# A change to a kernel

A Trainium2 kernel in raw Bass. Each change is traced through the code before it is run; then its result is given, and at the end why.

## The inputs

From the reference program:

~~~python
kernel_name = 'mk_seq_postln_d1_jaxref_r8_549e9b'
_drawn_inputs = setup_inputs
def setup_inputs(seed: int=0):
    np.random.seed(seed)
    _w = jnp.asarray
    def _L0_attn_setup():
        import jax, jax.numpy as jnp
        import numpy as np
        HEAD_NUM = 16
        NEG_BIG = 1000000.0
        key = jax.random.key(seed)
        ks = jax.random.split(key, 5)
        E = 128
        B, S = (1, 512)
        x = jax.random.normal(ks[0], (B, S, E), dtype=jnp.float32)
        W1 = jax.random.normal(ks[1], (E, 3 * E), dtype=jnp.float32) * (1.0 / np.sqrt(E))
        b1 = jax.random.normal(ks[2], (3 * E,), dtype=jnp.float32) * 0.02
        Wp = jax.random.normal(ks[3], (E, E), dtype=jnp.float32) * (1.0 / np.sqrt(E))
        bp = jax.random.normal(ks[4], (E,), dtype=jnp.float32) * 0.02
        return {'x': x, 'W1': W1, 'b1': b1, 'Wp': Wp, 'bp': bp}
    _L0_attn_in = _L0_attn_setup()
    def _L0_ffn_setup():
        import jax, jax.numpy as jnp
        import numpy as np
        DIM = 128
        def _reference_tuple_inner(x, W_r, W_k, W_v, mu_r, mu_k):
            B, T, C = x.shape
            x_prev = jnp.concatenate([jnp.zeros((B, 1, C), x.dtype), x[:, :-1, :]], axis=1)
            xr = mu_r * x + (1.0 - mu_r) * x_prev
            xk = mu_k * x + (1.0 - mu_k) * x_prev
            r = jax.nn.sigmoid(jnp.einsum('btc,dc->btd', xr, W_r))
            k = jnp.einsum('btc,dc->btd', xk, W_k)
            k_act = jnp.square(jax.nn.relu(k))
            out = r * jnp.einsum('btc,dc->btd', k_act, W_v)
            new_state = x[:, -1, :]
            return (out, new_state)
        key = jax.random.key(seed)
        ks = jax.random.split(key, 6)
        B, T, C = (8, 256, DIM)
        x = jax.random.normal(ks[0], (B, T, C), dtype=jnp.float32)
        s = 1.0 / np.sqrt(C)
        W_r = jax.random.uniform(ks[1], (C, C), jnp.float32, -s, s)
        W_k = jax.random.uniform(ks[2], (C, C), jnp.float32, -s, s)
        W_v = jax.random.uniform(ks[3], (C, C), jnp.float32, -s, s)
        mu_r = jax.random.uniform(ks[4], (C,), jnp.float32)
        mu_k = jax.random.uniform(ks[5], (C,), jnp.float32)
        return {'x': x, 'W_r': W_r, 'W_k': W_k, 'W_v': W_v, 'mu_r': mu_r, 'mu_k': mu_k}
    _L0_ffn_in = _L0_ffn_setup()
    _d = {'L0_attn_x': _L0_attn_in['x'], 'L0_attn_W1': _L0_attn_in['W1'], 'L0_attn_b1': _L0_attn_in['b1'], 'L0_attn_Wp': _L0_attn_in['Wp'], 'L0_attn_bp': _L0_attn_in['bp'], 'L0_ffn_W_r': _L0_ffn_in['W_r'], 'L0_ffn_W_k': _L0_ffn_in['W_k'], 'L0_ffn_W_v': _L0_ffn_in['W_v'], 'L0_ffn_mu_r': _L0_ffn_in['mu_r'], 'L0_ffn_mu_k': _L0_ffn_in['mu_k']}
    _x0 = _d['L0_attn_x']
    _d['L0_attn_x'] = jax.random.normal(jax.random.fold_in(jax.random.key(seed), 1), (16, 512, 128), dtype=_x0.dtype)
    del _x0
    return _d
def setup_inputs(seed=0):
    import zlib
    import numpy as np
    out = dict(_drawn_inputs(seed))
    spreads = {}
    factors = {'L0_attn_b1': 3.065, 'L0_attn_bp': 2.784, 'L0_ffn_W_r': 3.182, 'L0_ffn_mu_r': 6.298}
    for name, (base, spread) in spreads.items():
        noise = np.random.default_rng([zlib.crc32(name.encode()), seed]).standard_normal(out[name].shape)
        drawn = base * np.exp(spread * noise) if base else spread * noise
        out[name] = jnp.asarray(drawn.astype(out[name].dtype))
    for name, factor in factors.items():
        out[name] = (out[name] * factor).astype(out[name].dtype)
    return out
~~~

## The kernel

This version passes the check below. Parts that the changes do not touch are left out, as marked.

~~~python
from contextlib import ExitStack
import concourse.bass as bass
from concourse import mybir
F32 = mybir.dt.float32
BF16 = mybir.dt.bfloat16
ACT = mybir.ActivationFunctionType
ALU = mybir.AluOpType
AX_X = mybir.AxisListType.X
P = 128
BATCH, SEQ, E = 16, 512, 128
HEADS, DH = 16, 8
PAIRS = HEADS // 2
BLK = 128
SQUARE = 32
SQUARES = SEQ // SQUARE
HROWS = 64
QBLK = 64
NQBLK = SEQ // QBLK
TT = SEQ // P
CHUNKS = 5
GROUPS = 2 * CHUNKS
BANKS = 3
QUARTET = 4
TERMS = 6 * DH
MROWS = 2
PARTS = 3
SLOTS = 6
COPIES = ((0, PARTS), (PARTS, 2), (PARTS + 2, 1))
MAXIMA = QUARTET * NQBLK
COLUMNS = 5
LOADED = 16 * 2 * 2
EPS = 1e-5
MASKED = -1e30
SCALE = DH ** -0.5
C_IDENT, C_DUP, C_MASK, C_END = 0, 128, 256, 320
OFFSET = {"X": 3, "A": 2, "S": 1, "T": 0, "D": -1, "E": -2, "F": -3}
FIRST_STEP, LAST_STEP = -2, 17
SPARE_USES = {
    ("A", "q"): (0, 0), ("A", "k"): (1, 0),
    ("S", "v0"): (6, 0), ("S", "v1"): (9, 0),
    ("D", "project"): (4, 0), ("D", "hT"): (7, 0),
    ("E", "key"): (2, 0), ("E", "gate"): (3, 0), ("E", "value"): (5, 0),
}
LATE = ("T", "D", "E", "F")
EARLY_OPS = (("k", 0),)
LEAD = 0
OUTPUTS_FIRST = (CHUNKS + 3,)
def bank(n):
    return n % BANKS
def bank_free(n):
    return n - BANKS + 1
def active(stage, b):
    return 0 <= b + OFFSET[stage] < BATCH
def before(stage, b):
    return min(max(b + OFFSET[stage], 0), BATCH)
def late(b, g):
    t = GROUPS * b + g + LEAD
    return t // GROUPS, t % GROUPS
FINISHED = {("project", BATCH - 1), ("hT", BATCH - 1), ("key", BATCH - 1), ("gate", BATCH - 1), ("value", BATCH - 1),
            ("key", BATCH - 2), ("gate", BATCH - 2), ("value", BATCH - 2)}
MOVED = {}
def spare_bank(use, n):
    return 1 if (use, n) in EARLY_OPS else 0
def spare_order():
    order = {}
    for b in range(FIRST_STEP, LAST_STEP + 1):
        for g in range(GROUPS):
            for place in range(2):
                due = [(stage, use, frame) for (stage, use), at in SPARE_USES.items()
                       for frame, fg in [late(b, g) if stage in LATE else (b, g)]
                       if MOVED.get((use, before(stage, frame)), at) == (fg, place) and active(stage, frame)]
                assert len(due) <= 1, due
                order[b, g, place] = [(stage, use, before(stage, frame)) for stage, use, frame in due
                                      if (use, before(stage, frame)) not in FINISHED]
    return order
ORDER = spare_order()
def shifted(b, g, by):
    at = GROUPS * b + g + by
    return at // GROUPS, at % GROUPS
def spare_counts():
    counts, used = {}, {}
    for uses in ORDER.values():
        for _, use, n in uses:
            k = spare_bank(use, n)
            counts[use, n] = used.get(k, 0)
            used[k] = counts[use, n] + 1
    return counts
COUNTS = spare_counts()
def exp_chunk(c, i):
    if c == CHUNKS - 1:
        return [(i - i % 2 + j, i % 2, 2, SEQ // 2 * j, SEQ // 2) for j in range(2)]
    head = (c // 2 + i) % 2
    if c % 2 == 0:
        return [(i, head, 0, 0, SEQ)]
    return [(i, head, 1, 0, SEQ - BLK), (i, head, 3, SEQ - BLK, BLK)]
def max_chunk(c):
    wide = SEQ - QBLK * c
    if c in (0, CHUNKS - 1):
        return [(NQBLK - 1 - c, 0, wide)]
    return [(NQBLK - 1 - c, 0, wide), (c - 1, wide, SEQ - wide)]
def half_of(i, hh):
    return hh ^ (i % 2)
def block_program(nc, x, xT_in, W1, columns, Wp, bp, Wff, consts, out):
    with ExitStack() as ctx:
        def sb(name, shape, dt=F32):
            return ctx.enter_context(nc.sbuf_tensor(name, shape, dt))
        def ps(name, shape):
            return ctx.enter_context(nc.psum_tensor(name, shape, F32))
        def sem(name):
            return ctx.enter_context(nc.semaphore(name))
        cst = sb("cst", [P, C_END])
        ident = cst[:, C_IDENT:C_IDENT + P]
        dup = sb("dup", [P, P], BF16)
        qmask = sb("qmask", [P, 2, QBLK], BF16)
        w1p = sb("w1p", [E, 3, E])
        wffT = sb("wffT", [E, 3, E])
# ... lines 117 to 124 left out
        half_power = sb("half_power", [P, TT])
        xT = sb("xT", [P, BANKS, SEQ])
        qk_rest = sb("qk_rest", [P, 2, SEQ])
        qk_parts = sb("qk_parts", [P, 2 * (SLOTS - 1), SEQ], BF16)
# ... lines 129 to 165 left out
        last_result = sb("last_result", [P, TT, E])
        tps = ps("tps", [P, BANKS, SEQ])
        sps = ps("sps", [P, BANKS, SEQ])
        ops = ps("ops", [P, SEQ])
        spare = ps("spare", [P, SEQ])
        d_parts = nc.dram_tensor("d_parts", (2, 2, 2, PAIRS, DH, SLOTS, SEQ), BF16, kind="Internal").ap()
        d_max = nc.dram_tensor("d_max", (2, MROWS, 2, MAXIMA, QBLK), BF16, kind="Internal").ap()
# ... lines 173 to 179 left out
        setup_pe = sem("setup_pe")
        setup_act = sem("setup_act")
        setup_dve = sem("setup_dve")
        armed = sem("armed")
# ... lines 184 to 188 left out
        qk_high = sem("qk_high")
        qk_middle = sem("qk_middle")
        first_out = [sem("first_out0"), sem("first_out1")]
        parts_out = sem("parts_out")
        ops_in = [sem("ops_in0"), sem("ops_in1")]
        s_done = sem("s_done")
        s_reduced = sem("s_reduced")
        max_turned = sem("max_turned")
        max_high = sem("max_high")
        max_split = sem("max_split")
        max_out = sem("max_out")
        max_in = [sem("max_in0"), sem("max_in1")]
        t_done = sem("t_done")
        exp_done = sem("exp_done")
        masked = sem("masked")
        pv_done = sem("pv_done")
        o_copied = sem("o_copied")
        turned_done = sem("turned_done")
        inv_done = sem("inv_done")
        attn_done = sem("attn_done")
        attnT_done = sem("attnT_done")
        xbias_done = sem("xbias_done")
        stats_done = sem("stats_done")
        moments_done = sem("moments_done")
        vareps_done = sem("vareps_done")
        rstd_done = sem("rstd_done")
        h_done = sem("h_done")
        step_done = sem("step_done")
        scaled_done = sem("scaled_done")
        mixed_done = sem("mixed_done")
        ksq_done = sem("ksq_done")
        z_done = sem("z_done")
        stats2_done = sem("stats2_done")
        moments2_done = sem("moments2_done")
        vareps2_done = sem("vareps2_done")
        rstd2_done = sem("rstd2_done")
        product2_done = sem("product2_done")
        shift2_done = sem("shift2_done")
        result_done = sem("result_done")
        stored = sem("stored")
        finish = {name: sem("finish_" + name) for name in (
            "project", "y", "stats", "moments", "rstd", "h", "hT", "hT_copied", "step", "mix_k", "mix_r", "key", "relu",
            "ksq", "gate", "gate_copied", "value", "gated", "z", "stats2", "moments2", "rstd2", "result")}
        key_written = sem("key_written")
        key_copied = sem("key_copied")
        gate_written = sem("gate_written")
        gate_copied = sem("gate_copied")
        value_written = sem("value_written")
        gated_done = sem("gated_done")
        def wait(eng, semaphore, value):
            if value > 0:
                eng.wait_ge(semaphore, value)
        def is_written(eng, use, n, taken=None):
            if 0 <= n < BATCH and spare_bank(use, n) != taken:
                eng.wait_ge(spare_written[spare_bank(use, n)], COUNTS[use, n] + 1)
        def is_read(eng, use, n, taken=None):
            if 0 <= n < BATCH and spare_bank(use, n) != taken:
                eng.wait_ge(spare_read[spare_bank(use, n)], COUNTS[use, n] + 1)
        def part(i, t):
            return qk_parts[:, t if i == 0 else 2 * PARTS - 1 - t, :]
        spares = [spare, ops]
        def run_steps(step):
            for b in range(FIRST_STEP, LAST_STEP + 1):
                step(b)
        block = ctx.enter_context(nc.Block())
        LAST = BATCH - 1
        HALF = SEQ // 2
        first_banks = [spare, sps[:, 1]]
        gate_banks = [tps[:, 0], tps[:, 1]]
        value_banks = [tps[:, 2], sps[:, 2]]
        def tiles_of(half):
            return range(2 * half, 2 * half + 2)
        def load_operand(queue, par, half, qk_i, hh):
            prs = slice(QUARTET * half, QUARTET * half + QUARTET)
            r = HROWS * hh
            queue.dma_start((qop, kop)[qk_i][r:r + TERMS, par, prs, :],
                            d_parts[par, qk_i, hh, prs].rearrange("p d s n -> (d s) p n")).then_inc(ops_in[half], 16)
        def parts_apart(w):
            apart = SLOTS - w
            return qk_parts[:, 0:2 * apart].rearrange("r (k t) n -> r k t n", k=2)[:, :, 0:w]
        @block.sync
        def _(sp):
            sp.dma_start(xT[:, 0], xT_in[0]).then_inc(xT_loaded[0], 16)
            sp.dma_start(cst[:], consts).then_inc(consts_in, 16)
            sp.dma_start(wp[:], Wp).then_inc(weights_in, 16)
            sp.dma_start(bp_row[:], bp.rearrange("(o n) -> o n", o=1)).then_inc(weights_in, 16)
            sp.dma_start(wffT[:], Wff).then_inc(weights_in, 16)
            def load_max(par, half, count):
                wait(sp, max_split, count + 1)
                for hh in range(2):
                    for part in range(2):
                        r = HROWS * hh + SQUARE * part
                        sp.dma_start(d_max[half, :, hh, :, SQUARE * part:SQUARE * part + SQUARE].rearrange("i r q -> r i q"),
                                     max_parts[r:r + SQUARE]).then_inc(max_out, 16)
                wait(sp, max_out, 64 * (count + 1))
                for hh in range(2):
                    r = HROWS * hh + TERMS
                    for odd in range(2):
                        sp.dma_start(qop[r:r + MROWS, par, QUARTET * half + odd:QUARTET * half + QUARTET:2, :],
                                     d_max[half, :, half_of(odd, hh)].rearrange(
                                         "i (p o a) q -> o i p (a q)", o=2, a=NQBLK)[odd])\
                            .then_inc(max_in[half], 16)
            def step(b):
                par, other = b % 2, 1 - b % 2
                if active("D", b):
                    wait(sp, xbias_done, before("D", b))
                    sp.dma_start(xres[:], x[b + OFFSET["D"]].rearrange("(t p) e -> p t e", p=P)).then_inc(xres_in, 16)
                if active("S", b):
                    wait(sp, parts_out, 48 * before("S", b))
                    wait(sp, t_done, 4 * GROUPS * before("T", b))
                    wait(sp, s_done, 4 * GROUPS * before("S", b))
                    for hh in range(2):
                        load_operand(sp, other, 1, 0, hh)
                        load_operand(sp, other, 1, 1, hh)
                if active("T", b):
                    load_max(par, 1, 2 * before("T", b) + 1)
                if active("X", b):
                    n = before("X", b)
                    is_written(sp, "v1", n - BANKS)
                    sp.dma_start(xT[:, n % BANKS], xT_in[b + OFFSET["X"]]).then_inc(xT_loaded[n % BANKS], 16)
                if active("A", b) and before("A", b) == 0:
                    for i in range(2):
                        sp.wait_ge(qk_split, i + 1)
                        for slot, w in COPIES:
                            sp.dma_start(d_parts[par, i, :, :, :, slot:slot + w].rearrange("h p d t n -> (h p d) t n"),
                                         parts_apart(w)[:, i]).then_inc(first_out[i], 16)
                    sp.wait_ge(first_out[0], 48)
                    for hh in range(2):
                        load_operand(sp, par, 0, 0, hh)
                    sp.wait_ge(first_out[1], 48)
                    load_operand(sp, par, 0, 1, 0)
                elif active("A", b):
                    n = before("A", b)
                    wait(sp, qk_split, 2 * (n + 1))
                    wait(sp, ops_in[0], LOADED * n)
                    wait(sp, ops_in[1], LOADED * before("S", b))
                    for slot, w in COPIES:
                        sp.dma_start(d_parts[par, :, :, :, :, slot:slot + w].rearrange("k h p d t n -> (h p d) k t n"),
                                     parts_apart(w)).then_inc(parts_out, 16)
                    wait(sp, parts_out, 48 * n)
                    if active("T", b):
                        wait(sp, t_done, 4 * GROUPS * before("T", b) + 4 * CHUNKS)
                    if active("S", b):
                        wait(sp, s_done, 4 * GROUPS * before("S", b) + 2 * GROUPS)
                    for hh in range(2):
                        load_operand(sp, par, 0, 0, hh)
                        load_operand(sp, par, 0, 1, hh)
                if active("S", b):
                    load_max(other, 0, 2 * before("S", b))
                if active("F", b) and before("F", b) < LAST:
                    wait(sp, result_done, before("F", b) + 1)
                    sp.dma_start(out[b + OFFSET["F"]].rearrange("(t p) e -> p t e", p=P), result[:]).then_inc(stored, 16)
# ... lines 341 to 343 left out
                sp.dma_start(out[LAST].rearrange("(t p) e -> p t e", p=P)[:, 2 * half:2 * half + 2],
                             last_result[:, 2 * half:2 * half + 2, :]).then_inc(stored, 16)
            sp.wait_ge(stored, 16 * (BATCH + 1))
        @block.tensor
        def _(pe):
            def setup_rest():
                pe.wait_ge(weights_in, 16 * 3)
                pe.wait_ge(setup_dve, 1)
                pe.wait_ge(biases_in, 16)
                nc.tensor.matmul(tps[:, 1, 0:E], ones[:], bp_row[:], start=True, stop=False)
                nc.tensor.matmul(tps[:, 1, 0:E], scalars[:, 2:3].to_broadcast([E, P]), wp[:], start=False, stop=True)\
                    .then_inc(setup_pe, 1)
            def tokens_by_weights(spare, tokensT, weights):
                for t in range(TT):
                    last = nc.tensor.matmul(spare[:, P * t:P * t + P], tokensT[:, P * t:P * t + P], weights,
                                            start=True, stop=True)
                return last
            def by_weights(bank, half, tokensT, weights):
                for i, t in enumerate(tiles_of(half)):
                    last = nc.tensor.matmul(bank[:, P * i:P * i + P], tokensT[:, P * t:P * t + P], weights,
                                            start=True, stop=True)
                return last
            def spare_use(use, n):
                k, par = spare_bank(use, n), n % 2
                spare = spares[k]
                wait(pe, spare_read[k], COUNTS[use, n])
                if use in ("q", "k"):
                    wait(pe, xT_loaded[n % BANKS], 16 * (n // BANKS + 1))
                    if n == 0:
                        pe.wait_ge(w1_in, 16)
                    last = nc.tensor.matmul(spare[:], w1p[:, "qk".index(use), :], xT[:, n % BANKS], start=True, stop=True)
                elif use in ("v0", "v1"):
                    last = by_weights(spare, int(use[-1]), xT[:, n % BANKS], w1p[:, 2, :])
                elif use == "project":
                    wait(pe, attnT_done, n + 1)
                    last = tokens_by_weights(spare, attnT, wp[:])
                elif use == "hT":
                    if n == 0:
                        pe.wait_ge(consts_in, 16)
                    wait(pe, h_done, n + 1)
                    for t in range(TT):
                        last = nc.tensor.transpose(spare[:, P * t:P * t + P], h[:, par, t, :], ident)
                elif use == "key":
                    wait(pe, mixed_done, 2 * n + 1)
                    last = nc.tensor.matmul(spare[:], wffT[:, 1, :], mixed[:, 1, :], start=True, stop=True)
                elif use == "gate":
                    wait(pe, mixed_done, 2 * n + 2)
                    last = tokens_by_weights(spare, mixed[:, 0, :], wffT[:, 0, :])
                elif use == "value":
                    wait(pe, ksq_done, n + 1)
                    last = tokens_by_weights(spare, ksq, value_weights[:])
                last.then_inc(spare_written[k], 1)
            def t_chunks(batch, g, i):
                n, par = 4 * GROUPS * batch + 4 * g + i, batch % 2
                half, c = divmod(g, CHUNKS)
                if n == 0:
                    pe.wait_ge(setup_act, 2)
                    pe.wait_ge(kop_ones, 16 * 2)
                if c == 0 and i == 0:
                    wait(pe, max_in[half], 64 * (batch + 1))
                wait(pe, exp_done, bank_free(n + 1))
                chunks = [exp_chunk(c, i), exp_chunk(c, i + 1)]
                for j in range(len(chunks[0])):
                    for k in range(2):
                        t, hh, a, off, w = chunks[k][j]
                        pair = QUARTET * half + t
                        r = slice(HROWS * hh, HROWS * hh + TERMS + MROWS)
                        last = nc.tensor.matmul(tps[:, bank(n + k), off:off + w],
                                                kop[r, par, pair, BLK * a:BLK * a + BLK],
                                                qop[r, par, pair, BLK * a:SEQ], start=True, stop=True)
                        if j == len(chunks[0]) - 1:
                            last.then_inc(t_done, 1)
            def s_masks(batch, g, i):
                n = 4 * GROUPS * batch + 4 * g + i
                half, c = divmod(g, CHUNKS)
                wait(pe, s_reduced, bank_free(n + 1))
                if n == 0:
                    pe.wait_ge(setup_dve, 1)
                blocks = max_chunk(c)
                for k in range(2):
                    r = slice(HROWS * k, HROWS * k + QBLK)
                    dst = sps[:, bank(n + k), :]
                    if len(blocks) == 1:
                        dst, src = dst[:, blocks[0][2] - QBLK:blocks[0][2]], qmask[r, 0, :]
                    else:
                        apart = blocks[1][2]
                        dst = dst[:, SEQ - 2 * apart:].rearrange("p (j s) -> p j s", j=2)[:, :, apart - QBLK:]
                        src = qmask[r]
                    nc.tensor.matmul(dst, dup[r, :], src, start=True, stop=False, skip_group_check=True)
            def s_chunks(batch, g, i):
                n, par = 4 * GROUPS * batch + 4 * g + i, batch % 2
                half, c = divmod(g, CHUNKS)
                if c == 0 and i == 0:
                    wait(pe, ops_in[half], LOADED * (batch + 1))
                blocks = max_chunk(c)
                for j, (a, off, w) in enumerate(blocks):
                    for k in range(2):
                        pair = QUARTET * half + i + k
                        for hh in range(2):
                            r = slice(HROWS * hh, HROWS * hh + TERMS)
                            out = HROWS * half_of(i + k, hh)
                            last = nc.tensor.matmul(sps[out:out + QBLK, bank(n + k), off:off + w],
                                                    qop[r, par, pair, QBLK * a:QBLK * a + QBLK],
                                                    kop[r, par, pair, 0:w], start=False,
                                                    stop=j == len(blocks) - 1, skip_group_check=True)
                        if j == len(blocks) - 1:
                            last.then_inc(s_done, 1)
            def pv(batch, g):
                par = batch % 2
                half, c = divmod(g, CHUNKS)
                if c == 0:
                    wait(pe, o_copied, 2 * batch + half)
                    if half == 0:
                        is_read(pe, "v1", batch)
                        if batch == 0:
                            for use, n in EARLY_OPS:
                                is_read(pe, use, n)
                wait(pe, masked, GROUPS * batch + g + 1)
                by_pair = sorted((t, hh, j, i) for i in range(QUARTET)
                                 for j, (t, hh, _, _, _) in enumerate(exp_chunk(c, i)))
                per_pair = len(by_pair) // QUARTET
                for k in range(per_pair):
                    for t in range(QUARTET):
                        _, hh, j, i = by_pair[per_pair * t + k]
                        _, _, a, off, w = exp_chunk(c, i)[j]
                        last = nc.tensor.matmul(ops[32 * t:32 * t + 32, BLK * a:SEQ],
                                                vop[:, par, a, QUARTET * half + t, hh, :],
                                                probs[:, g % 2, i, off:off + w],
                                                start=c == 0, stop=c == CHUNKS - 1, skip_group_check=True)
                last.then_inc(pv_done, 1)
            def step(b):
                if b == 1 - OFFSET["A"]:
                    setup_rest()
                for g in range(GROUPS):
                    tb, tg = late(b, g)
                    for i in range(0, QUARTET, 2):
                        if active("T", tb):
                            t_chunks(before("T", tb), tg, i)
                        if active("S", b):
                            s_masks(before("S", b), g, i)
                            s_chunks(before("S", b), g, i)
                        for _, use, n in ORDER[b, g, i // 2]:
                            spare_use(use, n)
                        if i == 0 and tg in OUTPUTS_FIRST and active("T", tb):
                            pv(before("T", tb), tg - 1)
                    if tg == 0 and active("D", tb):
                        pv(before("D", tb), GROUPS - 1)
                    elif tg > 0 and tg not in OUTPUTS_FIRST and active("T", tb):
                        pv(before("T", tb), tg - 1)
            run_steps(step)
            pe.wait_ge(s_reduced, 4 * GROUPS * BATCH)
            is_read(pe, "hT", LAST - 1)
            is_read(pe, "v1", LAST)
            wait(pe, attnT_done, LAST + 1)
            for half in range(2):
                by_weights(first_banks[half], half, attnT, wp[:]).then_inc(finish["project"], 1)
            wait(pe, mixed_done, 2 * LAST - 1)
            nc.tensor.matmul(sps[:, 0], wffT[:, 1, :], mixed[:, 1, :], start=True, stop=True).then_inc(key_written, 1)
            wait(pe, mixed_done, 2 * LAST)
            tokens_by_weights(sps[:, 2], mixed[:, 0, :], wffT[:, 0, :]).then_inc(gate_written, 1)
            for half in range(2):
                pe.wait_ge(finish["h"], half + 1)
                for i, t in enumerate(tiles_of(half)):
                    last = nc.tensor.transpose(first_banks[half][:, P * i:P * i + P], h[:, LAST % 2, t, :], ident)
                last.then_inc(finish["hT"], 1)
            wait(pe, ksq_done, LAST)
            tokens_by_weights(sps[:, 0], ksq, value_weights[:]).then_inc(value_written, 1)
            def finish_key(half):
                pe.wait_ge(finish["mix_k"], half + 1)
                nc.tensor.matmul(first_banks[half][:, 0:HALF], wffT[:, 1, :],
                                 mixed[:, 1, HALF * half:HALF * half + HALF], start=True, stop=True)\
                    .then_inc(finish["key"], 1)
            def finish_gate(half):
                pe.wait_ge(finish["mix_r"], half + 1)
                by_weights(gate_banks[half], half, mixed[:, 0, :], wffT[:, 0, :]).then_inc(finish["gate"], 1)
            def finish_value(half):
                pe.wait_ge(finish["ksq"], half + 1)
                if half == 1:
                    pe.wait_ge(gate_copied, 1)
                by_weights(value_banks[half], half, ksq, value_weights[:]).then_inc(finish["value"], 1)
# ... lines 524 to 530 left out
        def _(act):
# ... lines 532 to 539 left out
            def setup_rest():
                act.wait_ge(weights_in, 16 * 3)
                nc.scalar.activation(value_weights[:], wffT[:, 2, :], ACT.Copy, scale=0.5).then_inc(setup_act, 1)
                act.wait_ge(setup_pe, 1)
                nc.scalar.copy(bias_row[:], tps[:, 1, 0:E]).then_inc(setup_act, 1)
            def spare_use(use, n):
                if use in ("project", "value"):
# ... lines 547 to 550 left out
                if use in ("v0", "v1"):
                    half = int(use[-1])
                    if n == 0:
                        act.wait_ge(vop_cleared, 2)
                    wait(act, pv_done, GROUPS * (n - 1))
                    places = vop[:, par, 2 * half:2 * half + 2].rearrange("k t p h (c d) -> k (t p) (h c) d", d=DH)
                    ins = nc.scalar.copy(places[:, :, 0:6:5, :],
# ... lines 558 to 575 left out
                ins.then_inc(spare_read[k], 1)
            def exp_chunk_of(batch, g, i):
                half, c = divmod(g, CHUNKS)
                if i == 0:
                    wait(act, pv_done, GROUPS * batch + g - 1)
                n = 4 * GROUPS * batch + 4 * g + i
                wait(act, t_done, n + 1)
                nc.scalar.activation(probs[:, g % 2, i, :], tps[:, bank(n), :], ACT.Exp, scale=SCALE)\
                    .then_inc(exp_done, 1)
            def copy_o(n, half):
                wait(act, turned_done, 2 * n + half - 1)
                wait(act, pv_done, GROUPS * n + CHUNKS * (half + 1))
                nc.scalar.copy(osum[:, half, :], ops[:]).then_inc(o_copied, 1)
            def split_middle(n, i):
                is_read(act, "qk"[i], n)
                nc.scalar.copy(part(i, 1), qk_rest[:, i, :]).then_inc(qk_middle, 1)
            def normalise(n, half):
                wait(act, shift2_done, n + 1)
                wait(act, stored, 16 * n)
                for t in tiles_of(half):
                    last = nc.scalar.activation(result[:, t, :], z[:, t, :], ACT.Identity, bias=shift[:, t:t + 1],
                                                scale=rstd[:, 1, t:t + 1])
                if half == 1:
                    last.then_inc(result_done, 1)
            def step(b):
                if b == 1 - OFFSET["A"]:
                    act.wait_ge(first_out[1], 48)
                    load_operand(act, b % 2 ^ 1, 0, 1, 1)
                    setup_rest()
                for g in range(GROUPS):
                    tb, tg = late(b, g)
                    for place in range(2):
                        if active("T", tb):
                            exp_chunk_of(before("T", tb), tg, 2 * place)
                            exp_chunk_of(before("T", tb), tg, 2 * place + 1)
                        if place == 0 and tg == 1 and active("D", tb):
                            copy_o(before("D", tb), 1)
                        if place == 0 and tg == CHUNKS + 1 and active("T", tb):
                            copy_o(before("T", tb), 0)
                        for _, use, n in ORDER[b, g, place]:
                            spare_use(use, n)
                        if place == 0 and tg in (4, 5) and active("F", tb) and before("F", tb) < LAST - 2:
                            normalise(before("F", tb), tg - 4)
                    if g in (2, 3) and active("A", b) and before("A", b) > 0:
                        split_middle(before("A", b), g - 2)
                    if g in (0, 1) and active("A", b) and before("A", b) == 0:
                        split_middle(0, g)
            run_steps(step)
            act.wait_ge(key_written, 1)
            act.wait_ge(ksq_done, LAST - 1)
            nc.scalar.activation(krelu[:], sps[:, 0], ACT.Relu).then_inc(key_copied, 1)
            act.wait_ge(gate_written, 1)
            is_read(act, "value", LAST - 2)
            nc.scalar.activation(gate[:], sps[:, 2], ACT.Tanh, scale=0.5).then_inc(gate_copied, 1)
            for half in range(2):
                normalise(LAST - 2, half)
            act.wait_ge(mixed_done, 2 * LAST)
            for half in range(2):
                act.wait_ge(finish["hT"], half + 1)
                nc.scalar.copy(hT[:, 1 + HALF * half:1 + HALF * half + HALF], first_banks[half][:, 0:HALF])\
                    .then_inc(finish["hT_copied"], 1)
            act.wait_ge(ksq_done, LAST)
            for half in range(2):
                cols = slice(HALF * half, HALF * half + HALF)
                act.wait_ge(finish["key"], half + 1)
                nc.scalar.activation(krelu[:, cols], first_banks[half][:, 0:HALF], ACT.Relu).then_inc(finish["relu"], 1)
                act.wait_ge(finish["gate"], half + 1)
                nc.scalar.activation(last_gate[:, cols], gate_banks[half][:, 0:HALF], ACT.Tanh, scale=0.5)\
                    .then_inc(finish["gate_copied"], 1)
        @block.vector
        def _(dve):
            nc.vector.memset(one_rows[:], -1.0).then_inc(ones_ready, 1)
            nc.vector.memset(ones[:], 1.0)
            nc.vector.memset(hT[:, 0:1], 0.0)
            nc.vector.memset(half_power[:], -0.5).then_inc(armed, 1)
            dve.wait_ge(consts_in, 16)
            nc.vector.tensor_copy(dup[:], cst[:, C_DUP:C_DUP + P])
            for j in range(2):
                last = nc.vector.tensor_copy(qmask[:, j, :], cst[:, C_MASK:C_MASK + QBLK])
            last.then_inc(setup_dve, 1)
            dve.wait_ge(biases_in, 16)
            def reduce_chunk(batch, g, i):
                n, par = 4 * GROUPS * batch + 4 * g + i, batch % 2
                half, c = divmod(g, CHUNKS)
                wait(dve, s_done, n + 1)
                for a, off, w in max_chunk(c):
                    last = nc.vector.reduce_max(rowmax[:, par, QUARTET * half + i, a:a + 1],
                                                sps[:, bank(n), off:off + w], axis=AX_X)
                last.then_inc(s_reduced, 1)
            def layer_norm_moments(src, i, n, done_stats, done_moments):
                for t in range(TT):
                    last = nc.vector.bn_stats(out=stats[:, i, t, :], in_=src[:, t, :])
                last.then_inc(done_stats, 1)
                wait(dve, done_stats, n + 1)
                for t in range(TT):
                    last = nc.vector.bn_aggr(out=moments[:, i, t, :], in_=stats[:, i, t, :])
                last.then_inc(done_moments, 1)
            def spare_use(use, n):
                if use not in ("q", "k", "project", "value"):
                    return
                k = spare_bank(use, n)
                spare = spares[k]
                if use in ("q", "k"):
                    i = "qk".index(use)
                    wait(dve, qk_high, 2 * n + i + 1)
                    wait(dve, qk_split, 2 * (n - 1) + i + 1)
                    last = nc.vector.scalar_tensor_tensor(qk_rest[:, i, :], spare[:], scalars[:, i:i + 1], part(i, 0),
                                                          ALU.add, ALU.subtract)
                elif use == "project":
                    wait(dve, xbias_done, n + 1)
                    is_written(dve, use, n)
                    last = nc.vector.tensor_tensor(y[:].rearrange("p t e -> p (t e)"), spare[:],
                                                   xbias[:].rearrange("p t e -> p (t e)"), ALU.add)
                elif use == "value":
                    wait(dve, z_done, n)
                    is_read(dve, "gate", n, k)
                    is_written(dve, use, n)
                    last = nc.vector.scalar_tensor_tensor(gated[:], gate[:], 1.0, spare[:], ALU.add, ALU.mult)
                last.then_inc(spare_read[k], 1)
            def turn_maxima(n, half):
                wait(dve, s_reduced, 4 * GROUPS * n + 2 * GROUPS * (half + 1))
                wait(dve, max_split, 2 * n + half)
                nc.vector.transpose(maxT[:], rowmax[:, n % 2, QUARTET * half:QUARTET * half + QUARTET, :].rearrange(
                    "p a b -> p (a b)")).then_inc(max_turned, 1)
            def turn_sums(n, half):
                m = 2 * n + half
                wait(dve, o_copied, m + 1)
                wait(dve, attn_done, m)
                nc.vector.transpose(turned[:].rearrange("q b s h d -> q (b s h d)"), osum[:, half, :])\
                    .then_inc(turned_done, 1)
                wait(dve, turned_done, m + 1)
                nc.vector.reciprocal(inv[:, half], turned[:, :, 1, :, 0]).then_inc(inv_done, 1)
            def divide(n, half):
                m = 2 * n + half
                wait(dve, inv_done, m + 1)
                wait(dve, attnT_done, n)
                nc.vector.tensor_tensor(attn[:, :, half], turned[:, :, 0],
                                        inv[:, half].unsqueeze(3).to_broadcast([P, SQUARES, 2, DH]), ALU.mult)\
                    .then_inc(attn_done, 1)
            def turn_back(n):
                wait(dve, attn_done, 2 * n + 2)
                is_written(dve, "project", n - 1)
                nc.vector.transpose(attnT[:], attn[:].rearrange("q b s h d -> q (b s h d)")).then_inc(attnT_done, 1)
            def normalise(i, n, half, src, dst, done_rstd, done):
                wait(dve, done_rstd, n + 1)
                for t in tiles_of(half):
                    last = nc.vector.tensor_scalar(dst[:, t, :], src[:, t, :], moments[:, i, t, 0:1],
                                                   rstd[:, i, t:t + 1], ALU.subtract, ALU.mult)
                if half == 1:
                    last.then_inc(done, 1)
            def step(b):
                for g in range(GROUPS):
                    tb, tg = late(b, g)
                    if active("S", b):
                        reduce_chunk(before("S", b), g, 0)
                        reduce_chunk(before("S", b), g, 1)
                    if g == CHUNKS and active("S", b):
                        turn_maxima(before("S", b), 0)
                    if g == 0 and active("S", b - 1):
                        turn_maxima(before("S", b - 1), 1)
                    for _, use, n in ORDER[b, g, 0]:
                        spare_use(use, n)
                    if tg == 2 and active("D", tb):
                        turn_sums(before("D", tb), 1)
                    if tg == 3 and active("D", tb):
                        divide(before("D", tb), 1)
                        turn_back(before("D", tb))
                    if tg == CHUNKS + 2 and active("T", tb):
                        turn_sums(before("T", tb), 0)
                    if tg == CHUNKS + 3 and active("T", tb):
                        divide(before("T", tb), 0)
                    if tg == 6 and active("D", tb) and before("D", tb) < LAST:
                        normalise(0, before("D", tb), 1, y, h[:, before("D", tb) % 2], rstd_done, h_done)
                    if active("S", b):
                        reduce_chunk(before("S", b), g, 2)
                        reduce_chunk(before("S", b), g, 3)
                    for _, use, n in ORDER[b, g, 1]:
                        spare_use(use, n)
                    if tg == 4 and active("D", tb) and before("D", tb) < LAST:
                        n = before("D", tb)
                        is_read(dve, "project", n)
                        layer_norm_moments(y, 0, n, stats_done, moments_done)
                    if tg == 9 and active("E", tb) and before("E", tb) < LAST - 1:
                        n = before("E", tb)
                        wait(dve, z_done, n + 1)
                        layer_norm_moments(z, 1, n, stats2_done, moments2_done)
                    if tg == 5 and active("D", tb) and before("D", tb) < LAST:
                        n = before("D", tb)
                        wait(dve, z_done, n - 1)
                        normalise(0, n, 0, y, h[:, n % 2], rstd_done, h_done)
            run_steps(step)
            def finish_moments(half, src, stats, moments, made, to):
                for t in tiles_of(half):
                    last = nc.vector.bn_stats(out=stats[:, t, :], in_=src[:, t, :])
                last.then_inc(made, 1)
                dve.wait_ge(made, half + 1)
                for t in tiles_of(half):
                    last = nc.vector.bn_aggr(out=moments[:, t, :], in_=stats[:, t, :])
                last.then_inc(to, 1)
            def finish_normalise(half, src, dst, moments, rstd, ready, to):
                dve.wait_ge(ready, half + 1)
                for t in tiles_of(half):
                    last = nc.vector.tensor_scalar(dst[:, t, :], src[:, t, :], moments[:, t, 0:1], rstd[:, t:t + 1],
                                                   ALU.subtract, ALU.mult)
                last.then_inc(to, 1)
# ... lines 781 to 802 left out
            dve.wait_ge(value_written, 1)
            nc.vector.scalar_tensor_tensor(gated[:], gate[:], 1.0, sps[:, 0], ALU.add, ALU.mult).then_inc(gated_done, 1)
            def finish_square(half):
                cols = slice(HALF * half, HALF * half + HALF)
                dve.wait_ge(finish["relu"], half + 1)
                nc.vector.tensor_tensor(ksq[:, cols], krelu[:, cols], krelu[:, cols], ALU.mult)\
                    .then_inc(finish["ksq"], 1)
# ... lines 810 to 834 left out
        def _(pool):
# ... lines 836 to 841 left out
            pool.wait_ge(armed, 1)
            def mask_group(batch, g):
                wait(pool, exp_done, 4 * GROUPS * batch + 4 * g + 4)
                for _, _, _, off, _ in exp_chunk(g % CHUNKS, 0):
                    v = probs[:, g % 2, :, off:off + BLK]
                    last = nc.gpsimd.affine_select(out=v, in_=v, compare_op=ALU.is_ge, fill=0.0, base=0,
                                                   pattern=[[0, QUARTET], [1, BLK]], channel_multiplier=-1)
                last.then_inc(masked, 1)
            def split_low(n, i):
                wait(pool, qk_middle, 2 * n + i + 1)
                nc.gpsimd.tensor_tensor(part(i, 2), qk_rest[:, i, :], part(i, 1), ALU.subtract).then_inc(qk_split, 1)
            def split_max(n, half):
                m = 2 * n + half
                wait(pool, max_turned, m + 1)
                wait(pool, max_out, 64 * m)
                nc.gpsimd.tensor_scalar(max_parts[:, 0, :], maxT[:], 1.0, 0.0, ALU.mult, ALU.add).then_inc(max_high, 1)
                wait(pool, max_high, m + 1)
                nc.gpsimd.tensor_tensor(max_parts[:, 1, :], maxT[:], max_parts[:, 0, :], ALU.subtract)\
                    .then_inc(max_split, 1)
            def shift_of(n):
                wait(pool, rstd2_done, n + 1)
                nc.gpsimd.tensor_tensor(shift[:], moments[:, 1, :, 0], rstd[:, 1, :], ALU.mult).then_inc(product2_done, 1)
                wait(pool, product2_done, n + 1)
                nc.gpsimd.tensor_scalar(shift[:], shift[:], -1.0, None, ALU.mult).then_inc(shift2_done, 1)
            def inverse_deviation(i, n, done_moments, done_eps, done_rstd):
                wait(pool, done_moments, n + 1)
                nc.gpsimd.tensor_scalar(vareps[:, i, :], moments[:, i, :, 1], EPS, None, ALU.add).then_inc(done_eps, 1)
                wait(pool, done_eps, n + 1)
                nc.gpsimd.tensor_tensor(rstd[:, i, :], vareps[:, i, :], half_power[:], ALU.pow).then_inc(done_rstd, 1)
            def mix_step(n):
                is_read(pool, "hT", n)
                nc.gpsimd.tensor_tensor(step_d[:], hT[:, 1:SEQ + 1], hT[:, 0:SEQ], ALU.subtract)\
                    .then_inc(step_done, 1)
            def residual(n):
                if n == 0:
                    pool.wait_ge(setup_act, 2)
                wait(pool, xres_in, 16 * (n + 1))
                is_read(pool, "project", n - 1)
                nc.gpsimd.tensor_tensor(xbias[:], xres[:], bias_row[:].unsqueeze(1).to_broadcast([P, TT, E]),
                                        ALU.add).then_inc(xbias_done, 1)
            def mix_scale(n, i):
                wait(pool, step_done if i == 1 else mixed_done, n + 1 if i == 1 else 2 * n + 1)
                nc.gpsimd.tensor_scalar(scaled[:], step_d[:], mus[:, i:i + 1], None, ALU.mult).then_inc(scaled_done, 1)
            def mix_add(n, i):
                wait(pool, scaled_done, 2 * n + 2 - i)
                nc.gpsimd.tensor_tensor(mixed[:, i, :], scaled[:], hT[:, 0:SEQ], ALU.add).then_inc(mixed_done, 1)
            def step(b):
                for g in range(GROUPS):
                    tb, tg = late(b, g)
                    last_masks = active("T", tb) and before("T", tb) == LAST and tg >= GROUPS - 2
                    if last_masks:
                        mask_group(LAST, tg)
                    if tg == 0 and active("E", tb) and before("E", tb) < LAST - 1:
                        mix_add(before("E", tb), 0)
                    if tg == 1 and active("F", tb) and before("F", tb) < LAST - 2:
                        inverse_deviation(1, before("F", tb), moments2_done, vareps2_done, rstd2_done)
                        shift_of(before("F", tb))
                    if g == 4 and active("A", b):
                        split_low(before("A", b), 1)
                    if tg == 2 and active("D", tb) and before("D", tb) < LAST:
                        residual(before("D", tb))
                    if tg == 3 and active("E", tb) and before("E", tb) < LAST - 1:
                        n = before("E", tb)
                        is_read(pool, "key", n)
                        nc.gpsimd.tensor_tensor(ksq[:], krelu[:], krelu[:], ALU.mult).then_inc(ksq_done, 1)
                    if tg == 5 and active("D", tb) and before("D", tb) < LAST:
                        inverse_deviation(0, before("D", tb), moments_done, vareps_done, rstd_done)
                    if tg == 6 and active("E", tb) and before("E", tb) < LAST - 1:
                        n = before("E", tb)
                        is_read(pool, "value", n)
                        wait(pool, result_done, n)
                        nc.gpsimd.tensor_tensor(z[:].rearrange("p t e -> p (t e)"), gated[:],
                                                h[:, n % 2].rearrange("p t e -> p (t e)"), ALU.add).then_inc(z_done, 1)
                    if tg == 8 and active("D", tb) and before("D", tb) < LAST:
                        mix_step(before("D", tb))
                        mix_scale(before("D", tb), 1)
                    if tg == 9 and active("D", tb) and before("D", tb) < LAST:
                        mix_add(before("D", tb), 1)
                        mix_scale(before("D", tb), 0)
                    if active("T", tb) and not last_masks:
                        mask_group(before("T", tb), tg)
                    if g == 3 and active("A", b):
                        split_low(before("A", b), 0)
                    if g == CHUNKS and active("S", b):
                        split_max(before("S", b), 0)
                    if g == 0 and active("S", b - 1):
                        split_max(before("S", b - 1), 1)
# ... lines 929 to 935 left out
            def finish_deviation(half, moments, rstd, ready, to, made):
                ts = slice(2 * half, 2 * half + 2)
                pool.wait_ge(ready, half + 1)
                nc.gpsimd.tensor_scalar(vareps[:, 0, ts], moments[:, ts, 1], EPS, None, ALU.add).then_inc(vareps_done, 1)
                pool.wait_ge(vareps_done, made)
                nc.gpsimd.tensor_tensor(rstd[:, ts], vareps[:, 0, ts], half_power[:, ts], ALU.pow).then_inc(to, 1)
# ... lines 942 to 951 left out
def shape_constants(np):
    c = np.zeros((P, C_END), np.float32)
    c[:, C_IDENT:C_IDENT + P] = np.eye(P)
    c[:, C_DUP:C_DUP + P] = np.tile(np.eye(QBLK), (2, 2))
    c[:, C_MASK:C_MASK + QBLK] = np.tile(np.triu(np.full((QBLK, QBLK), MASKED), 1), (2, 1))
    return c
INPUTS = ["L0_attn_x", "L0_attn_W1", "L0_attn_b1", "L0_attn_Wp", "L0_attn_bp",
          "L0_ffn_W_r", "L0_ffn_W_k", "L0_ffn_W_v", "L0_ffn_mu_r", "L0_ffn_mu_k"]
def by_use(np, a):
    parts = a.reshape(a.shape[:-1] + (PAIRS, 2, 3, DH))
    return [np.swapaxes(parts[..., 0, :], -3, -2).reshape(a.shape[:-1] + (E,)),
            np.swapaxes(parts[..., 1, :], -3, -2).reshape(a.shape[:-1] + (E,)),
            parts[..., 2, :].reshape(a.shape[:-1] + (E,))]
def laid_out(np, x, W1, b1, Wp, bp, Wr, Wk, Wv, mu_r, mu_k):
    q, k, v = by_use(np, b1)
    def by_square(a):
        return np.swapaxes(a.reshape((2, QUARTET, 2 * DH) + a.shape[1:]), 0, 1).reshape(a.shape)
    return {
        "x": x,
        "x_by_channel": np.swapaxes(x, 1, 2),
        "W1": np.stack(by_use(np, W1), axis=1),
        "columns": np.stack([q, k, by_square(v), mu_r, mu_k], axis=1),
        "Wp": by_square(Wp),
        "bp": bp,
        "Wff": np.stack([Wr.T, Wk.T, Wv.T], axis=1),
        "shape_constants": shape_constants(np),
    }
def kernel(**inputs):
    import numpy as np
    import concourse.bacc as bacc
    from concourse.bass_utils import run_bass_kernel_spmd
    nc = bacc.Bacc("TRN2", target_bir_lowering=False, num_devices=1)
    arrays = {name: np.ascontiguousarray(a) for name, a in
              laid_out(np, *[np.asarray(inputs[name]) for name in INPUTS]).items()}
    args = [nc.dram_tensor(name, a.shape, mybir.dt.from_np(a.dtype), kind="ExternalInput").ap()
            for name, a in arrays.items()]
    args.append(nc.dram_tensor("out", (BATCH, SEQ, E), F32, kind="ExternalOutput").ap())
    block_program(nc, *args)
    return run_bass_kernel_spmd(nc, [arrays], core_ids=[0]).results[0]["out"]
~~~

## The check

Each version is built for the chip and then run in the instruction-level simulator with its race detector on. The run must end, and the outputs must be finite and agree with the reference within bounds. A version can fail by a data race, a semaphore race, a deadlock, NaN or inf, wrong values, a read of memory that it has not written, or a refusal by the build. The simulator fills memory that was never written with NaN and refuses most reads of bytes that still belong to an earlier tile. The race detector takes semaphore waits and drains, with what follows from them, as order. Queue order serves between TensorE's matmuls and transposes, except in the row-tile case below; on another engine it does not order a compute instruction's write after an earlier compute instruction's read, whatever the distance. It also counts as data races, when nothing orders them, two engines on one PSUM bank and 32-partition quadrant, reads included; two matmuls from different row tiles of one tiling mode into one bank and quadrant; and two Pool instructions in which different Q7 cores both read or both write the same 16 partitions, the cores being counted from each operand's start partition. A wait on an engine's compute instruction covers its earlier compute instructions. Most reads of SBUF or PSUM bytes last written under another tensor's name are refused, padding included.

## Change 1, to the kernel above

~~~diff
--- before.py
+++ after.py
@@ -47,6 +47,8 @@
 OUTPUTS_FIRST = (CHUNKS + 3,)
 def bank(n):
     return n % BANKS
+def wide_bank(n):
+    return (n + 2 * BANKS - (4 * GROUPS - BANKS)) % (2 * BANKS)
 def bank_free(n):
     return n - BANKS + 1
 def active(stage, b):
@@ -247,6 +249,11 @@
         def part(i, t):
             return qk_parts[:, t if i == 0 else 2 * PARTS - 1 - t, :]
         spares = [spare, ops]
+        def max_bank(n):
+            if n >= 4 * GROUPS:
+                return sps[:, bank(n), :]
+            side, at = divmod(wide_bank(n), BANKS)
+            return (sps, tps)[side][:, at, :]
         def run_steps(step):
             for b in range(FIRST_STEP, LAST_STEP + 1):
                 step(b)
@@ -402,6 +409,8 @@
                 if c == 0 and i == 0:
                     wait(pe, max_in[half], 64 * (batch + 1))
                 wait(pe, exp_done, bank_free(n + 1))
+                if n == 0:
+                    wait(pe, s_reduced, 4 * GROUPS - BANKS)
                 chunks = [exp_chunk(c, i), exp_chunk(c, i + 1)]
                 for j in range(len(chunks[0])):
                     for k in range(2):
@@ -416,13 +425,14 @@
             def s_masks(batch, g, i):
                 n = 4 * GROUPS * batch + 4 * g + i
                 half, c = divmod(g, CHUNKS)
-                wait(pe, s_reduced, bank_free(n + 1))
+                wait(pe, s_reduced, n + 1 - 2 * BANKS + 1 if batch == 0 else bank_free(n + 1))
                 if n == 0:
                     pe.wait_ge(setup_dve, 1)
+                    pe.wait_ge(setup_act, 2)
                 blocks = max_chunk(c)
                 for k in range(2):
                     r = slice(HROWS * k, HROWS * k + QBLK)
-                    dst = sps[:, bank(n + k), :]
+                    dst = max_bank(n + k)
                     if len(blocks) == 1:
                         dst, src = dst[:, blocks[0][2] - QBLK:blocks[0][2]], qmask[r, 0, :]
                     else:
@@ -442,7 +452,7 @@
                         for hh in range(2):
                             r = slice(HROWS * hh, HROWS * hh + TERMS)
                             out = HROWS * half_of(i + k, hh)
-                            last = nc.tensor.matmul(sps[out:out + QBLK, bank(n + k), off:off + w],
+                            last = nc.tensor.matmul(max_bank(n + k)[out:out + QBLK, off:off + w],
                                                     qop[r, par, pair, QBLK * a:QBLK * a + QBLK],
                                                     kop[r, par, pair, 0:w], start=False,
                                                     stop=j == len(blocks) - 1, skip_group_check=True)
@@ -660,7 +670,7 @@
                 wait(dve, s_done, n + 1)
                 for a, off, w in max_chunk(c):
                     last = nc.vector.reduce_max(rowmax[:, par, QUARTET * half + i, a:a + 1],
-                                                sps[:, bank(n), off:off + w], axis=AX_X)
+                                                max_bank(n)[:, off:off + w], axis=AX_X)
                 last.then_inc(s_reduced, 1)
             def layer_norm_moments(src, i, n, done_stats, done_moments):
                 for t in range(TT):
~~~

### Trace

**Step 1. The hunks.**
- Hunk 1 adds `wide_bank(n)` = (n + 6 − 37) % 6 = (n − 31) % 6.
- Hunk 2 adds `max_bank(n)`: for n ≥ 40 the old `sps[:, bank(n), :]`; for n < 40 one of six banks, values 0–2 in `sps`, 3–5 in `tps`.
- Hunk 3: the first `t_chunks` call gains `wait(pe, s_reduced, 37)`.
- Hunk 4: `s_masks` of batch 0 waits `s_reduced ≥ n − 4`, gains `setup_act ≥ 2` at n = 0, and writes `max_bank(n + k)`.
- Hunk 5: `s_chunks` matmuls write `max_bank(n + k)`.
- Hunk 6: `reduce_chunk` reads `max_bank(n)`.

**Step 2. The bank map.** (n − 31) % 6 = (n + 5) % 6.
- n=0 → tps2, n=1 → sps0, n=2 → sps1, n=3 → sps2, n=4 → tps0, n=5 → tps1, n=6 → tps2.
- n=34 → tps0, 35 → tps1, 36 → tps2, 37 → sps0, 38 → sps1, 39 → sps2.
- From 40 the old rule: 40 % 3 = 1 → sps1, 41 → sps2, 42 → sps0, 43 → sps1.
Writer and reader both call `max_bank` with the same n, and every slice is [128, 512] fp32, one bank, written by TensorE and read by VectorE.

**Step 3. Reuse inside batch 0.** Can chunk n + 1 overwrite a bank still being reduced? The call at even n writes the banks of chunks n and n + 1, last used by n − 6 and n − 5. Reduction of chunk m brings `s_reduced` to m + 1, so n − 4 is needed, and `n + 1 - 2 * BANKS + 1` is n − 4. At n=6 the wait is 2 (chunks 0, 1); at n=20 it is 16; at n=38 it is 34 (chunks 32, 33 on sps1, sps2). Calls n=0, 2, 4 have no `s_reduced` wait and use banks that no earlier chunk used. The mask matmul keeps `start=True` on its own bank.

**Step 4. `setup_act ≥ 2` and tps1.** `setup_rest` writes `tps[:, 1, 0:E]` and ScalarE copies it with the second visible `setup_act` increment. It runs at b = 1 − 2 = −1, and stage S of batch 0 starts at b = −1, after `setup_rest()` in the PE step. ScalarE reaches its `setup_rest` after `first_out[1] ≥ 48`, which depends on step −2 work and SP DMAs, none of which needs S chunks. No cycle forms. Lines 532–539 are left out; the two printed increments make 2, the constant `t_chunks` uses before first writing `tps`. Chunk 5 on tps1 therefore follows the copy.

**Step 5. Handing `tps` to stage T.** T of batch 0 starts at b = 0 and writes tps0 and tps1 at n=0, tps2 at n=2. The last S chunk on `tps` is 36, so `s_reduced ≥ 37` covers VectorE reads of 34, 35 and 36. All 40 chunks were issued by PE in step −1 and VectorE reduces them in step −1, so the wait is met. The ScalarE `Exp` reads follow `t_done`, hence those reductions.

**Step 6. The seam, call n=40.** Batch 1 uses `bank_free(n + 1)` = n − 1. The call n=40 writes sps1 and sps2 and waits `s_reduced ≥ 39`, which covers chunks 0–38. Under the old map chunk 41 reused the bank of 38. Under the new map sps1 was last used by 38, but sps2 by chunk 39, whose reduction is count 40. The constant 37 aligns 37 with sps0, while 37 % 3 = 1; the two maps are one bank apart. Question: does another wait on PE order chunk 41's mask matmul after `reduce_max` of chunk 39?

**Step 7. What PE waits on before `s_masks(1, 0, 0)`.** In step 0, g=0, i=0, `t_chunks(0, 0, 0)` comes first and holds `wait(pe, max_in[half], 64 * (batch + 1))`, that is `max_in[0] ≥ 64`. Those increments come from `load_max(other, 0, 0)` on SP in step −1, after `max_split ≥ 1`, `split_max(0, 0)`, `turn_maxima(0, 0)`. That transpose waits `s_reduced ≥ 20` and is issued at g=5, after reductions 20 and 21. It covers nothing near 39.
The same `load_max` stands on SP after the stage A branch of step −1 (n=1): `qk_split ≥ 4`, from `split_low(1, 1)` at g=4, and `s_done ≥ 20`. These trace back to VectorE's `spare_use("k", 1)` at g=1 and to PE itself.

**Step 8. The other waits.**
- `setup_act`, `kop_ones`: set-up only.
- `exp_done`: `bank_free(1)` is negative, no wait.
- `s_reduced ≥ 37`, then `≥ 39`: both short of 40.
- PE's last spare use in step −1 is `v1` at (9, 0): `spare_read[0]` reaches the count of the `v0` copy on ScalarE at g=6, which waits `vop_cleared` and on PE's write. `spare_use` on ScalarE is partly left out; it cannot depend on chunk 39, which PE issues only at g=9, i=2, after `v1`.
- `ops_in[0] ≥ 128` sits in `s_chunks`, after the mask matmuls; its DMAs were issued in SP's step −1 after `s_done ≥ 20`.
- `turn_maxima(0, 1)` waits `s_reduced ≥ 40`, but it feeds `max_in[1]`, which PE awaits only at g=5.
No chain reaches count 40.

**Step 9. The failure.** With `s_reduced` at 39, PE issues the k=0 mask matmul into sps1 and the k=1 one into `max_bank(41)` = sps2. For c=0, `max_chunk(0)` = [(7, 0, 512)], so the destination is columns 448–511, all 128 partitions. Chunk 39 has c=4: `max_chunk(4)` = [(3, 0, 256)], so VectorE reads columns 0–255 of sps2. The columns are disjoint, but the bank and quadrants are shared. The Trainium skill, "PSUM — Partial Sum Buffer", states that a different address in the same bank and quadrant still collides. The `s_chunks` matmuls of 41 then write columns 0–511 of sps2, over the bytes being reduced, with only `ops_in[0]` in between. In time as well, reduction 39 starts just as 38 signals, the moment PE is released.

**Step 10. After the seam.** Call n=42 waits 41 and writes sps0 (last 37) and sps1 (last 40, count 41): covered. Later calls, up to n=638, and the closing `s_reduced ≥ 640` follow the unchanged map.

**Step 11. Weighing.** Steps 3 to 5 close; no deadlock or illegal operand appears. The unordered pair of steps 6 to 9, TensorE writing sps2 for chunk 41 against VectorE's `reduce_max` of chunk 39, is missing an edge on every schedule. The detector should report it at the start of batch 1's maxima, before any wrong value could reach an output. The forecast is a data race on PSUM bank sps2.

Verdict before the run: it fails with a data race (chance of passing: 4 in 100).

### Result

The version failed with a data race.

~~~text
PsumBankConflict: PSUM bank conflict (core 0): PE WRITE(sps) and the earlier DVE READ(sps) both use PSUM bank 5, partitions 0-31, and nothing orders them: the earlier instruction is DVE instruction #76 and engine PE is only synchronized with DVE instructions through #75.
Prior Instruction I-9234 : DVE TensorReduce wait:S[s_done]>=40 out=[dt.float32@rowmax_set+59:[[128, 128], [1, 1]]] in=[dt.float32@sps_set+1024:[[1536, 128], [1, 256]]] op=AluOpType.max axis=AxisListType.X  update:S[s_reduced]++1
Current Instruction I-1007 :  PE Matmult out=[dt.float32@sps_set+1472:[[1536, 128], [1, 64]]] in=[dt.bfloat16@qmask_set+8192:[[128, 64], [1, 64]], dt.bfloat16@dup_set+8192:[[128, 64], [1, 128]]] start_tensor_calc=True stop_tensor_calc=False tile_size=(64, 128) tile_position=(64, 0) 
~~~

## Trying a fix

Steps 6 to 9 found this. The DVE read is reduction 39 (`s_done>=40`, `sps_set+1024`, sps2). The PE write at `sps_set+1472` is chunk 41's mask matmul, released at 39. `wide_bank` must end each side on `bank(n)`, so that the seam keeps its distance of three chunks.

~~~diff
--- before.py
+++ after.py
@@ -49,5 +49,5 @@
     return n % BANKS
 def wide_bank(n):
-    return (n + 2 * BANKS - (4 * GROUPS - BANKS)) % (2 * BANKS)
+    return bank(n) + BANKS * ((4 * GROUPS - 1 - n) // BANKS % 2)
 def bank_free(n):
     return n - BANKS + 1
~~~

Chunks 37, 38 and 39 now take sps1, sps2 and sps0, so chunks 40, 41 and 42 need counts 38, 39 and 40, and the waits give 39, 39 and 41. Reuse inside batch 0 stays six apart. Chunks 34 to 36 stay on `tps`, so 37 still covers the handover. Chunk 4 now takes tps1, after `setup_act`. The remaining risk is a hidden fault in left-out lines that touch these banks. Chance of passing: 92 in 100.

The patched version passed the check.

The run confirms that the bank order alone closes the seam: every added wait stands unchanged and no second fault appeared; the patched version was not run on a chip. The patch cures the fault. It adds no wait and gives up nothing of the change, since batch 0 keeps its six banks and a reuse distance of six. The "must" of the try is too strict: at the seam it is enough that the banks of chunks 37 to 39 match `bank(n)`, and with the first map a wait for `s_reduced` of 40 at the call n=40 would have ordered the pair too. No further place to mend shows in the printed code.

## Why change 1 failed

The deciding rule is on the Trainium skill page "PSUM — Partial Sum Buffer": two engines on one bank and quadrant need a semaphore order, even at disjoint columns. Before the change every chunk used `bank(n)`, so chunk 41 followed chunk 38 in its bank and the wait for 39 sufficed. On a chip the overlap would raise `PSUM_COLLISION` and can corrupt the read (not run).

The trace in hindsight. Step 6 decided it with its count of 40 against a wait of 39, and step 9 gave the pair of the message. The message also settles the question that steps 7 and 8 worked on: PE is synchronized with DVE only through #75, one short of #76, so no other chain covers that reduction. Step 4 (count of `setup_act`) and step 8 (ScalarE's `spare_use`) rested partly on left-out lines. The patched version keeps the waits of steps 3 to 5 and passed, which agrees with their closing in the simulator.

To carry over. When one stretch of a loop gets a different PSUM bank rotation, list the last user of each bank for the first calls after the switch back, and compare its completion count with the wait that the old rotation computes. Where that wait falls short, look for another chain that reaches the count.
